# A change to a kernel

A Trainium2 kernel in raw Bass. Each change is traced through the code before it is run; then its result is given, and at the end why.

## The inputs

From the reference program:

~~~python
kernel_name = 'mk_cond_seq_d2_seqx_r4_29cc88'
~~~

The reference program's inputs, by name, type and shape:

~~~text
x: float32 [2, 1024, 288]
cond_1152: float32 [2, 288]
L0_cond_P: float32 [288, 64]
L0_cond_W: float32 [2016, 288]
L0_cond_b: float32 [2016]
L1_cond_qkv_w: float32 [288, 864]
L1_cond_qkv_b: float32 [864]
L1_cond_proj_w: float32 [288, 288]
L1_cond_proj_b: float32 [288]
L1_cond_fc1_w: float32 [288, 1152]
L1_cond_fc1_b: float32 [1152]
L1_cond_fc2_w: float32 [1152, 288]
L1_cond_fc2_b: float32 [288]
L1_cond_ada_w: float32 [288, 1728]
L1_cond_ada_b: float32 [1728]
~~~

## The kernel

This version passes the check below. Parts that the changes do not touch are left out, as marked.

~~~python
from contextlib import ExitStack
import concourse.bass as bass
from concourse import mybir
F32 = mybir.dt.float32
F16 = mybir.dt.float16
ALU = mybir.AluOpType
ACT = mybir.ActivationFunctionType
AX = mybir.AxisListType
B, T, D = 2, 1024, 288
R = 64
H, DH = 16, 18
MLP = 4 * D
P = 128
NT = B * T // P
CH = 512
NCH = B * T // CH
TPC = CH // P
BLK = ((0, 128), (128, 128), (256, 32))
NF = MLP // P
NSKEW = R * (R - 1) // 2
# ... lines 21 to 23 left out
FINE = 64.0
EPS = 1e-6
def build(nc, x, c, pmat, wskew, bskew, qkv_w, qkv_b, proj_w, proj_b, fc1_w, fc1_b, fc2_w, fc2_b, ada_w, ada_b, out):
    with ExitStack() as ctx:
        def sb(name, shape, dt=F32):
            return ctx.enter_context(nc.sbuf_tensor(name, shape, dt))
        def sem(name):
            return ctx.enter_context(nc.semaphore(name))
        psum = ctx.enter_context(nc.psum_tensor("psum", [P, 8, 512], F32))
        bank = [psum[:, i, :] for i in range(8)]
        X = sb("X", [P, NT, D])
# ... lines 35 to 37 left out
        ZT = big[:, 0:T]
        ROT = big[:, T:T + D].bitcast(F16).rearrange("p (s n) -> p s n", s=2)
        ZS = big[:, 5472:5472 + T].bitcast(F16).rearrange("p (s n) -> p s n", s=2)
        AD = big[:, T + D:T + 3 * D].rearrange("p (g n) -> p g n", g=2)
        ADA = big[:, o:o + 18 * D].rearrange("p (b n) -> p b n", b=3)
        o += 18 * D
        SW1 = big[:, o:o + 12 * D].rearrange("p (b n) -> p b n", b=3)
# ... lines 45 to 53 left out
        XT = big[:, 22528 - 3 * B * T:22528].rearrange("p (b t) -> p b t", b=3)
        stage = sb("stage", [P, 18 * D])
        SWQ = stage[:, 0:9 * D].rearrange("p (b n) -> p b n", b=3)
        SW2 = stage[:, 9 * D:18 * D].rearrange("p (b n) -> p b n", b=NF)
        WQ = sb("WQ", [P, 5, 3 * D], F16)
        WP = sb("WP", [P, B, 5, D], F16)
        W1 = sb("W1", [P, 5, MLP], F16)
        W2 = sb("W2", [P, 2, NF, D], F16)
        GATE = sb("GATE", [P, B, D])
        MOD = sb("MOD", [P, 4, 3, B])
# ... lines 64 to 69 left out
        def part(rows, *dims):
            n = 1
            for d in dims:
                n *= d
            a = scratch[0:rows, used[0]:used[0] + n]
            used[0] += n
            if len(dims) == 2:
                a = a.rearrange("p (a b) -> p a b", a=dims[0])
            if len(dims) == 3:
                a = a.rearrange("p (a b c) -> p a b c", a=dims[0], b=dims[1])
            return a
        VR = part(WROWS, 2, B, WTILES)
        BR = part(WROWS, WTILES)
# ... lines 83 to 88 stand in the diff
        PS = part(P, 3, R)
        PT2 = part(P, D)
        CT = part(P, 3, B)
        SC = part(P, 3, 3, B)
        GA = part(P, 2 * R + 2)
# ... lines 94 to 99 left out
        dg = part(R, 8)
        V2 = part(P, R)
        UP = part(R, B, R)
        NEGI = part(P, R)
        XX = part(P, 2 * R)
# ... lines 105 to 110 stand in the diff
        SC32 = scratch[:, o + 2 * D:o + 2 * D + 96].rearrange("p (b n) -> p b n", b=3)
        ST = sb("ST", [P, 2, 8, NT])
        MV = sb("MV", [P, 2, NT, 2])
        BN = sb("BN", [P, 2, 6])
        MX = sb("MX", [P, NCH, 64])
# ... lines 116 to 122 left out
        VGS = [big[:, 8192 + 2 * CH * i:8192 + 2 * CH * (i + 1)] for i in range(4)] + [scratch[:, 2 * CH * i:2 * CH * (i + 1)] for i in range(2)]
        VG = [v.rearrange("p (c g d) -> p c g d", c=2, g=16) for v in VGS]
        o += 2 * CH
        OT = [scratch[:, o + a_ * 5 * CH // 2:o + a_ * 5 * CH // 2 + CH] for a_ in range(2)]
        HT = scratch[:, o:o + 5 * CH].bitcast(F16).rearrange("p (a s n) -> p a s n", a=2, s=5)
# ... lines 128 to 130 left out
        HQ = stage[:, 0:4096].bitcast(F16).rearrange("p (a w h e c) -> p a w h e c", a=2, w=2, h=H, e=2)
# ... lines 132 to 142 left out
        vd = nc.dram_tensor("skew_entries", [B, NSKEW], F32, kind="Internal").ap()
        values_d = nc.dram_tensor("value_rows", [2 * NCH, 8, 2, 16, D], F32, kind="Internal").ap()
        in_p, in_c, in_w, in_br, in_ada, in_adab = (sem(n) for n in ("in_p", "in_c", "in_w", "in_br", "in_ada", "in_adab"))
        in_b2, x_bias = sem("in_b2"), sem("x_bias")
        in_wq, in_wp, in_w1, in_w2 = (sem(n) for n in ("in_wq", "in_wp", "in_w1", "in_w2"))
# ... lines 148 to 161 left out
        fill_ready, fill_done = sem("fill_ready"), sem("fill_done")
        skew_psum, skew_ready = sem("skew_psum"), sem("skew_ready")
        exp_psum, exp_sb = sem("exp_psum"), sem("exp_sb")
        diag, root, basis = sem("diag"), sem("root"), sem("basis")
        rot_psum, rot_sb, z_split = sem("rot_psum"), sem("rot_sb"), sem("z_split")
        delta_ready, x_rot = sem("delta_ready"), sem("x_rot")
        weights = sem("weights")
# ... lines 169 to 175 stand in the diff
        att_const = sem("att_const")
        col_ready, col_done = sem("col_ready"), sem("col_done")
        tail_ready, tail_act, tail_dve = sem("tail_ready"), sem("tail_act"), sem("tail_dve")
        v_copied = sem("v_copied")
        v_stored = [sem(f"v_stored{i}") for i in range(4)]
        v_in = [sem(f"v_in{i}") for i in range(2 * NCH)]
        mr_psum, mr_ready = sem("mr_psum"), sem("mr_ready")
# ... lines 183 to 185 left out
        pv_ready, o_sum, o_norm = (sem(n) for n in ("pv_ready", "o_sum", "o_norm"))
# ... lines 187 to 191 left out
        vg_clear, ot_ready, o_turned = sem("vg_clear"), sem("ot_ready"), sem("o_turned")
# ... lines 193 to 195 left out
        EXPM = bank[6]
        MISC = bank[7]
        TWOP, BELOW, IIP, ROTP = MISC[R:P, 0:R], MISC[:, 2 * R:3 * R + 2], bank[2][:, 0:2 * R], bank[5]
        UPPER, LOWER = slice(0, R), slice(R, P)
# ... lines 200 to 207 stand in the diff
        NFILL = FG + 5
# ... lines 209 to 228 stand in the diff
            n = B * (k - 7) if k < 12 else 5 + k - 7
            return range(n, min(n + (2 if k < 12 else 1), B * WTILES)) if k >= 7 else range(0)
        V_END = 33
        NEXP = 3 + SQUARINGS
        LAST = max(piece_at[-1] + 3, EXP_AT + NEXP + 3, R + 1)
# ... lines 234 to 239 left out
        def modulated(n):
            return n if n < NCH else n - NCH
        TRB = [bank[0], bank[1]]
        TR3 = [bank[0], bank[1], bank[4]]
        TR0 = [bank[0], bank[1], bank[7]]
        QB = [bank[7], bank[5], bank[6]]
        MXB, OB, PO = [bank[3], bank[4]], [bank[2], bank[7]], [bank[5], bank[6]]
# ... lines 247 to 251 left out
        NQ = 3 * TPC
        UB, CB = [bank[2], bank[5]], [bank[6], bank[7]]
        UNITS = 16 * B
        QSCALE = 8.0
        RANGE = 16.0
        MROW = 16.0
        MASK = (240.0, -60000.0)
        HALVES = 3 * DH
        MROWS = HALVES + 8
        jobs, slots = [], {}
        for pr in range(2 * NCH - 1):
# ... lines 263 to 265 left out
            if pr == 4:
                slots.setdefault(36, []).append(len(jobs))
                jobs.append(("max", 0))
        slots.setdefault(48, []).append(len(jobs))
        jobs.append(("max", 1))
        JOB = {j: i for i, j in enumerate(jobs)}
# ... lines 272 to 280 stand in the diff
        NSLOT = NQ * NCH + 1
        def unit(gu):
            n, i = divmod(gu, NQ)
            return n, i // 3, TILES[i // 3], i % 3
        def later(st):
# ... lines 286 to 289 left out
        def operand(s_, c_, w, g, rows):
            b, u = divmod(s_, 16)
            pr, v = divmod(4 * u + g, 16)
            at = 16 * P * pr + P * v
# ... lines 294 to 300 stand in the diff
            for b, (r0, n) in enumerate(BLK):
                sp.dma_start(PS[0:n, b, :], pmat[r0:r0 + n, :]).then_inc(in_p, 16)
            sp.wait_ge(ct_clear, 1)
            for b, (r0, n) in enumerate(BLK):
                sp.dma_start(CT[0:n, b, :], c[:, r0:r0 + n].rearrange("b p -> p b"), allow_slow_non_contiguous=True).then_inc(in_c, 16)
            sp.dma_start(BR, bskew.rearrange("(p t) -> p t", p=WROWS)).then_inc(in_br, 16)
            sp.dma_start(WL, wskew.rearrange("(p t) n -> p t n", p=WROWS)).then_inc(in_w, 16)
# ... lines 308 to 320 stand in the diff
                sp.dma_start(ADA[0:n, b, :], ada_w[r0:r0 + n, :]).then_inc(in_ada, 16)
            staged(proj_w, proj_b, SWP, in_wp)
            staged(fc1_w, fc1_b, SW1, in_w1)
            sp.dma_start(SW2, fc2_w.rearrange("(b p) n -> p b n", p=P)).then_inc(in_w2, 16)
            sp.wait_ge(v_all, 1)
            sp.dma_start(vd.rearrange("b (p t) -> p b t", p=WROWS), VR[:, 1]).then_inc(v_out_done, 16)
            sp.wait_ge(v_out_done, 16)
            sp.wait_ge(up_clear, 1)
            for i in range(0, R - 1, 2):
                at, rows = i * (2 * R - 1 - i) // 2, min(2, R - 1 - i)
                src = bass.AP(tensor=vd.tensor, offset=vd.offset + at, ap=[[R - 2 - i, rows], [NSKEW, B], [1, R - 1 - i]])
                sp.dma_start(UP[i:i + rows, :, i + 1:R], src, allow_slow_non_contiguous=True).then_inc(up_in, 16)
            sp.wait_ge(weights, 5)
            src = bass.AP(tensor=fc2_b.tensor, offset=fc2_b.offset, ap=[[0, P], [1, D]])
            sp.dma_start(B2ALL, src).then_inc(in_b2, 16)
            def store_values(pr, c_):
                k = 2 * pr + c_
                sp.wait_ge(v_copied, k + 1)
                dst = bass.AP(tensor=values_d.tensor, offset=values_d.offset + (2 * P * pr + 16 * c_) * D, ap=[[D, 16], [32 * D, 8], [1, D]])
                sp.dma_start(dst, SV[:, k % 4, :]).then_inc(v_stored[k % 4], 16)
            def spread_values(w):
                for c_ in range(2):
                    sp.wait_ge(v_stored[(2 * w + c_) % 4], 16 * (w // 2 + 1))
                if w < 6:
                    sp.wait_ge(vg_clear, 2 if w < 4 else 4)
                else:
# ... lines 347 to 353 stand in the diff
                else:
                    sp.wait_ge(mr_ready, n - 1)
                for c_ in range(2):
                    at = 32 * P * (n % 2)
                    row = QKT[n // 2][R * c_ + MROWS:R * c_ + MROWS + 1, 0, at:at + 32 * P]
                    sp.dma_start(row, MRT[32 * c_:32 * c_ + 32, n, :]).then_inc(max_in[n], 16)
# ... lines 360 to 378 left out
        def _(pool):
            steps = [0]
            def chain(ins):
                steps[0] += 1
                ins.then_inc(pool_step, 1)
                pool.wait_ge(pool_step, steps[0])
# ... lines 385 to 388 left out
            chain(pool.affine_select(out=ident[:, :], in_=ident[:, :], compare_op=ALU.not_equal, fill=1.0, base=0,
                                     pattern=[[-1, P]], channel_multiplier=1))
            for g in range(2):
                half = below[R * g:R * g + R, :]
                chain(pool.affine_select(out=half, in_=half, compare_op=ALU.is_gt, fill=0.0, base=LAG * g,
                                         pattern=[[-1, R + 2]], channel_multiplier=1))
# ... lines 395 to 406 left out
            chain(pool.tensor_copy(order.rearrange("p (v m) -> p v m", v=16), ident.rearrange("p (m v) -> p v m", m=8)))
            chain(pool.tensor_copy(ident16[:, :], ident[:, :]))
            pool.memset(MOD[:, :, :, :], 0.0).then_inc(consts, 1)
            pool.wait_ge(consts, 2)
            chain(pool.memset(lowrow[:, :], 0.0))
# ... lines 412 to 423 stand in the diff
                pool.tensor_tensor(dst[r, 4, :], src[r, 2, :], dst[r, 4, :], ALU.add).then_inc(weights, 1)
            pool.wait_ge(in_w2, 16)
            chain(pool.tensor_scalar(SW2, SW2, FINE, None, ALU.mult))
            chain(pool.tensor_copy(W2[:, 0], SW2))
            pool.tensor_tensor(W2[:, 1], SW2, W2[:, 0], ALU.subtract).then_inc(weights, 1)
# ... lines 429 to 434 stand in the diff
                chain(pool.tensor_scalar(HQ[:, a_, 0, :, e, HALVES:MROWS], hot, MASK[0], None, ALU.mult))
                chain(pool.tensor_scalar(HQ[:, a_, 1, :, e, HALVES:MROWS], hot, -MASK[1], MASK[1], ALU.mult, ALU.add))
# ... lines 437 to 453 stand in the diff
            pool.wait_ge(vg_clear, 2)
            pool.wait_ge(in_wp, 96)
            pool.wait_ge(fill_done, FG + 3)
            for b in range(B):
                r = slice(0, 98)
                chain(pool.tensor_tensor(WPG[:, 0:2, :], SWP[:, 0:2, :], GATE0[:, b, :].unsqueeze(1).broadcast_to([P, 2, D]), ALU.mult))
                chain(pool.tensor_copy(WP[:, b, 0:2, :], WPG[:, 0:2, :]))
                pool.tensor_tensor(WP[:, b, 2:4, :], WPG[:, 0:2, :], WP[:, b, 0:2, :], ALU.subtract).then_inc(folded, 1)
                chain(pool.tensor_tensor(WPG[r, 2, :], SWP[r, 2, :], GATE0[r, b, :], ALU.mult))
                chain(pool.tensor_copy(WP[r, b, 4, :], WPG[r, 2, :]))
# ... lines 464 to 474 stand in the diff
                chain(pool.tensor_scalar(GB2[:, b, :], GATE[:, b, :], FINE * FINE, None, ALU.mult))
                chain(pool.tensor_tensor(GB2[:, b, :], GB2[:, b, :], B2ALL, ALU.mult))
            for t in range(NT):
                pool.wait_ge(proj_mul, t + 1)
                pool.tensor_tensor(X[:, t, :], X[:, t, :], YT[:, t % 6, :], ALU.add).then_inc(x_mid, 1)
            for t in range(NT):
                pool.wait_ge(xn_main, TPC * (NCH + t // TPC) + t % TPC + 1)
                pool.wait_ge(g_low, NF * min(t // TPC + 1, TPC - 1) + 2 * (t % TPC) + 1)
                pool.tensor_tensor(X[:, t, :], X[:, t, :], GB2[:, t // 8, :], ALU.add).then_inc(x_bias, 1)
        @block.tensor
        def _(pe):
# ... lines 486 to 498 left out
            def filler(n, p_):
                f = FILL[n % 2]
                if p_ == 0 and n >= 2:
                    pe.wait_ge(fill_done, n - 1)
                if work[n] == "P'":
                    h, b = divmod(p_, 3)
                    r0, k = BLK[b]
                    mm = pe.matmul(f[R * h:R * h + R, r0:r0 + k], PS[0:k, b, :], ident[0:k, 0:k], start=True, stop=True)
                elif work[n] == "mod":
                    if p_ == 0:
# ... lines 509 to 514 stand in the diff
                        pe.wait_ge(in_adab, 32)
                        pe.wait_ge(silu, 1)
                    for j, v in enumerate(ADA_ROWS[int(work[n][-1])]):
                        o_, cols = f[32 * j:32 * j + 32, 0:D], slice(D * v, D * v + D)
# ... lines 519 to 521 left out
                        else:
                            bias = GATEB[:, j, :] if work[n] == "ada 1" else ADAB[:, cols]
# ... lines 524 to 557 left out
            def exp_step(n):
# ... lines 559 to 561 left out
                src = YY[:, n % 2, :]
                for h in range(2):
                    cols = slice(R * h, R * h + R)
# ... lines 565 to 569 left out
            for k in range(LAST):
# ... lines 571 to 580 left out
                if 0 <= j < R - 1:
                    if k == LAG:
                        pe.wait_ge(consts, 2)
                    pe.wait_ge(new, k + 2)
                    pe.matmul(out, NEGI[LOWER, j:j + 1].broadcast_to([R, R]), GA[LOWER, k:R + k + 1], start=False, stop=False)
                    pe.wait_ge(a_sign, j + 1)
                    pe.matmul(out, SG[LOWER, j:j + 1].broadcast_to([R, R]), GA[LOWER, k:R + k + 1],
# ... lines 588 to 594 stand in the diff
                if 0 <= k - EXP_AT - 2 < NEXP:
                    exp_step(k - EXP_AT - 2)
                for i, (n, p_) in enumerate(pieces):
                    if piece_at[i] == k:
# ... lines 599 to 657 left out
            def turn(n, blocks=(0, 1, 2)):
                attended = NCH <= n < 2 * NCH
                if attended:
                    pe.wait_ge(o_norm, 8 * ((n - NCH) // 2 + 1))
                for b in blocks:
                    r0, k = BLK[b]
                    idx = 3 * n + b
# ... lines 665 to 670 stand in the diff
                        cols = slice(P * j, P * j + P)
                        rows = 96 if b == 2 else P
                        if b == 0 and not attended:
                            pe.wait_ge(xn_main, TPC * modulated(n) + j + 1)
                        if b == 2 and not attended:
                            pe.wait_ge(xn_ready, modulated(n) + 1)
# ... lines 677 to 689 left out
            def maxima(s_):
                if s_ % 4 == 0 and s_ < UNITS - 4:
                    pe.wait_ge(col_done, JOB[(s_ // 4, 1, 3)] + 1)
                if s_ == UNITS - 4:
                    pe.wait_ge(tail_act, 4)
                    pe.wait_ge(tail_dve, 4)
                if s_ == 0:
                    pe.wait_ge(x_rot, NT)
# ... lines 698 to 706 stand in the diff
                return pe.transpose(out[0:64, 0:P], MX[:, n, :], ident[:, :])
            def turn_heads(out, pr, w, q):
                pe.wait_ge(qk_low, lows(6 * pr + 3 + w))
                for hh in range(4):
# ... lines 711 to 713 left out
            def job(i):
                if i == 0:
                    pe.wait_ge(att_const, TPC)
                    pe.wait_ge(fill_done, NFILL)
                if i >= 2:
                    pe.wait_ge(col_done, i - 1)
# ... lines 720 to 722 left out
            def tail_job(i):
                if i < 2:
                    pe.wait_ge(col_done, len(jobs) + i - 1)
                elif i % 2:
                    pe.wait_ge(tail_dve, i // 2)
                else:
                    pe.wait_ge(tail_act, i // 2)
                turn_heads(CB[i % 2], *TAIL[i]).then_inc(tail_ready, 1)
            def qkv(gu):
                n, i, a, w = unit(gu)
                if gu % NQ == 0:
# ... lines 734 to 747 stand in the diff
            for t, parts in ((0, slice(0, 2)), (1, slice(0, 2)), (0, slice(2, 3)), (1, slice(2, 3)), (2, slice(0, 3)), (3, slice(0, 3))):
                delta(t, parts)
            for _ in range(3):
                clock(PIV[1], ident[:, :], 2 * P)
# ... lines 752 to 784 left out
            def values(s_):
                w, q = divmod(s_, 4)
                pe.wait_ge(exp_done, s_ + 1)
                if q == 0:
                    pe.wait_ge(v_in[w], 128)
                for c_ in range(2):
                    if q == 0 and w:
                        pe.wait_ge(ot_ready, 2 * w + c_ - 1)
                    for g in range(4):
                        mm = pe.matmul(PO[c_][32 * g:32 * g + 32, P * q:P * q + P], VG[w % 6][:, c_, 4 * q + g, :],
                                       E[:, s_ % 2, c_, P * g:P * g + P], start=True, stop=True)
                mm.then_inc(pv_ready, 1)
            def turn_values(w):
                if w == 1:
                    pe.wait_ge(mr_ready, 1)
                if w:
                    pe.wait_ge(o_norm, 2 * w)
                for c_ in range(2):
                    pe.wait_ge(ot_ready, 2 * w + c_ + 1)
                    for q in range(4):
                        mm = pe.transpose(OB[c_][:, P * q:P * q + P], OT[c_][:, P * q:P * q + P], ident[:, :])
# ... lines 806 to 808 left out
            pe.wait_ge(cast_done, 3 * NCH)
            scores(0)
            pe.wait_ge(tail_act, 4)
            pe.wait_ge(tail_dve, 4)
            pe.wait_ge(qk_low, lows(NQ * NCH - 1))
            pe.wait_ge(v_copied, NT)
            for st in range(UNITS + 3):
                if 1 <= st < UNITS:
                    scores(st)
                for s_ in later(st):
                    maxima(s_)
# ... lines 820 to 831 stand in the diff
                    t = TPC * (n - NCH) + j
                    if t >= 3:
                        pe.wait_ge(proj_mul, t - 2)
                    for p_, (a_, w_, r) in enumerate(PARTS):
                        if j == 0 and p_ == 6:
                            pe.wait_ge(split_done, 3 * n + 3)
# ... lines 838 to 843 left out
            def fc1(n):
                pe.wait_ge(split_done, 3 * n + 2)
                if n == 2 * NCH:
                    pe.wait_ge(weights, 4)
                for m in range(NF):
                    if m in TURN1_AT.get(n, ()):
                        turn(n + 1, (TURN1_AT[n].index(m),))
                    idx = NF * (n - 2 * NCH) + m
# ... lines 852 to 860 left out
            def fc2(n, j):
# ... lines 862 to 868 left out
                cols = slice(P * j, P * j + P)
# ... lines 870 to 880 left out
        def _(act):
            act.wait_ge(in_c, 48)
            act.activation(SC[:, 0], CT[:, :, :], ACT.Exp, scale=-1.0).then_inc(silu_e, 1)
            def fill_out(n):
                act.wait_ge(fill_ready, n + 1)
                f = FILL[n % 2] if n <= FG else MISC
                if n > FG:
                    g, b = divmod(n - FG - 1, 2)
                    if n == FG + 1:
                        act.wait_ge(weights, 4)
                    cp = act.mul(GATE[:, b, :], f[:, 0:D], 1.0 / (FINE * FINE)) if g else act.mul(GATE0[:, b, :], f[:, 0:D], FINE)
                elif work[n] == "P'":
                    cp = act.copy(PT2[:, :], f[:, 0:D])
# ... lines 894 to 905 stand in the diff
                    cp = act.copy(AD[0:rows, g, :], f[0:rows, 0:D])
                else:
                    i, b = work[n]
                    if b < 3:
                        k = BLK[b][1]
                        cp = act.copy(XT[0:k, b, CH * i:CH * i + CH], f[0:k, :])
                    else:
                        act.wait_ge(v_all, 1)
                        cp = act.mul(ZT[:, CH * i:CH * i + CH], f[:, :], 1.0 / RANGE)
                cp.then_inc(fill_done, 1)
            for k in range(LAST + 1):
                if k < R - 1:
                    act.wait_ge(piv_inv, k + 1)
                    act.activation(RHO[:, k:k + 1], RI[UPPER, k:k + 1], ACT.Sqrt, scale=1.0).then_inc(rho_ready, 1)
# ... lines 920 to 937 left out
            def turn_out(n, l, blocks=(0, 1, 2)):
                if 2 <= n < NCH:
                    act.wait_ge(qk_ready, NQ * (n - 1))
# ... lines 941 to 946 left out
                for b in blocks:
                    idx = 3 * n + b
                    act.wait_ge(tr_ready, idx + 1)
                    rows = 96 if b == 2 else P
                    batch = (n % NCH) // 2
                    src, high = (TR3[b] if l is None else TR0[b] if n == 0 else TRB[idx % 2])[0:rows, :], HT[0:rows, n % 2, 4 if b == 2 else b, :]
# ... lines 953 to 958 stand in the diff
                    for dst, s_ in ((full, t32_ready), (high, cast_done)):
                        act.activation(dst, src, ACT.Identity, scale=MOD[0:rows, 2 * l + 1, b, batch:batch + 1],
                                       bias=MOD[0:rows, 2 * l, b, batch:batch + 1]).then_inc(s_, 1)
            def high(gu):
                n, i, a, w = unit(gu)
                pr, e = 2 * n + i // 2, i % 2
                act.wait_ge(qk_ready, gu + 1)
                if w == 2:
# ... lines 967 to 969 left out
                    act.mul(SV[:, k % 4, :], UB[gu % 2][:, 0:D], 1.0 / (FINE * FINE)).then_inc(v_copied, 1)
# ... lines 971 to 975 left out
                src = UB[gu % 2][:, 0:D].rearrange("p (h d) -> p h d", h=H)
                dst = HQ[:, pr % 2, w, :, e, 0:HALVES].rearrange("p h (s d) -> p h s d", s=3)
                act.mul(dst[:, :, 0:2, :] if w else dst[:, :, 0:3:2, :], src.unsqueeze(2).broadcast_to([P, H, 2, DH]),
                        QSCALE / (FINE * FINE)).then_inc(qk_high, 1)
            def job_out(i):
                act.wait_ge(col_ready, i + 1)
                src = CB[i % 2]
                if jobs[i][0] == "max":
                    act.mul(MRT[:, jobs[i][1], :], src[0:64, 0:P], 1.0 / MROW).then_inc(col_done, 1)
                    return
# ... lines 986 to 995 stand in the diff
            norm_root(0)
            turn_out(0, 0)
            for gu in range(NSLOT):
                n, m = divmod(gu, NQ)
# ... lines 1000 to 1015 left out
            def exponentials(s_):
                act.wait_ge(s_ready, s_ + 1)
                if s_ >= 2:
                    act.wait_ge(pv_ready, s_ - 1)
                act.activation(E[:, s_ % 2, :, :], psum[:, 3:5, :] if s_ > PAIRED and s_ % 2 else psum[:, 0:2, :], ACT.Exp, scale=DH ** -0.5 / (QSCALE * QSCALE)).then_inc(exp_done, 1)
            def values_out(w):
                act.wait_ge(pv_ready, 4 * w + 4)
# ... lines 1023 to 1029 stand in the diff
                    exponentials(st)
                if st in ROWS_LATER:
                    act.wait_ge(mr_psum, ROWS_LATER[st] - 1)
                    act.mul(MRT[:, ROWS_LATER[st], :], ROWS_BANK[st][0:64, 0:P], 1.0 / MROW).then_inc(mr_ready, 1)
# ... lines 1034 to 1036 left out
            def product_out(t):
# ... lines 1038 to 1040 left out
                act.mul(YT[:, t % 6, :], QB[t % 3][:, 0:D], 1.0 / (FINE * FINE)).then_inc(proj_mul, 1)
# ... lines 1042 to 1053 left out
            def gelu(n):
                for m in range(NF):
# ... lines 1056 to 1059 left out
                    idx = NF * (n - 2 * NCH) + m
# ... lines 1061 to 1067 left out
        def _(dve):
# ... lines 1069 to 1094 left out
            def exp_out(n):
                dst = YY[:, (n + 1) % 2, :]
# ... lines 1097 to 1162 left out
            def stat(l, t):
                idx = NT * l + t
# ... lines 1165 to 1188 left out
            def source(n, l, tiles=range(TPC)):
                if 2 <= n < NCH or n >= 2 * NCH + 2:
                    dve.wait_ge(tr_ready, 3 * n - 3)
                for j in tiles:
                    t = TPC * (n % NCH) + j
                    dve.tensor_scalar(XN[:, n % 2, j, 0:D], X[:, t, :], MV[:, l, t, 0:1], ST[:, l, 6, t:t + 1],
                                      ALU.subtract, ALU.mult).then_inc(xn_main, 1)
                if tiles[-1] < TPC - 1:
                    return
                dve.wait_ge(xn_main, TPC * (modulated(n) + 1))
                dve.tensor_copy(XN[:, n % 2, :, D:DX].rearrange("p t (a c) -> p t a c", a=2),
                                XN[:, n % 2, :, D - 32:D].unsqueeze(2).broadcast_to([P, TPC, 2, 32])).then_inc(xn_ready, 1)
            def split(n, blocks=(0, 1, 2)):
                for b in blocks:
                    idx = 3 * n + b
                    dve.wait_ge(cast_done, idx + 1)
                    rows = slice(32, 64) if b == 2 else slice(0, P)
                    low = HT[rows, n % 2, 4 if b == 2 else 2 + b, :]
                    high = HT[rows, n % 2, 4 if b == 2 else b, :]
# ... lines 1208 to 1221 stand in the diff
                dve.tensor_tensor(X[:, t, :], FILL[t % 2][:, 0:D], X[:, t, :], ALU.add).then_inc(x_rot, 1)
                if not measured:
                    return
# ... lines 1225 to 1228 left out
                    dve.wait_ge(x_rot, t + 1)
                    stat(0, t)
            for t in range(TPC):
                dve.wait_ge(delta_ready, t + 1)
# ... lines 1233 to 1239 stand in the diff
            split(0, (0, 1))
            rotated(TPC + 2, False)
            split(0, (2,))
            rotated(TPC + 3, False)
            dve.wait_ge(x_rot, TPC + 3)
            stat(0, TPC + 1)
            def low(gu):
# ... lines 1247 to 1251 left out
                src = UB[gu % 2][:, 0:D].rearrange("p (h d) -> p h d", h=H)
                rows = HQ[:, pr % 2, w, :, e]
# ... lines 1254 to 1256 left out
            for gu in range(NSLOT):
# ... lines 1258 to 1275 left out
                if n + 2 < NCH:
                    if m == 2 * TPC:
                        norm_var(n + 2)
                    if m == 2 * TPC + 1:
                        norm_scales(n + 2)
                    if m in (2 * TPC + 2, 2 * TPC + 3):
# ... lines 1282 to 1288 stand in the diff
                n, q = divmod(w, 2)
                b = n // 2
                if w == 0:
                    dve.wait_ge(weights, 5)
                    dve.wait_ge(tail_ready, 8)
                for c_ in range(2):
                    i = 2 * w + c_
                    dve.wait_ge(o_turned, i + 1)
                    if w:
                        dve.wait_ge(o_norm, i - 1)
                    po = OB[c_].rearrange("p (g d) -> p g d", g=16)
                    dve.reciprocal(RD[:, w % 2, c_, :], po[:, :, DH]).then_inc(o_sum, 1)
                    dve.wait_ge(o_sum, i + 1)
                    dve.tensor_tensor(AO[:, b, :, :, TPC * (n % 2) + 2 * c_ + q, :],
                                      po[:, :, 0:DH].rearrange("p (a e) d -> p a e d", e=2),
                                      RD[:, w % 2, c_, :].rearrange("p (a e) -> p a e", e=2).unsqueeze(3).broadcast_to([P, 8, 2, DH]),
                                      ALU.mult).then_inc(o_norm, 1)
            def values_out(w):
# ... lines 1307 to 1313 stand in the diff
                if st >= DVE_AT and st % 4 == 0:
                    values_out(st // 4 - 1)
                if st >= 4 and st % 4 == 2:
                    normalise(st // 4 - 1)
            dve.wait_ge(o_norm, UNITS // 2)
# ... lines 1319 to 1341 left out
            def gelu_split(n):
                c_ = n - 2 * NCH
                for m in range(NF):
# ... lines 1345 to 1349 left out
                    idx = NF * c_ + m
# ... lines 1351 to 1397 left out
~~~

## The check

Each version is built for the chip and then run in the instruction-level simulator with its race detector on. The run must end, and the outputs must be finite and agree with the reference within bounds. A version can fail by a data race, a semaphore race, a deadlock, NaN or inf, wrong values, a read of memory that it has not written, or a refusal by the build. The simulator fills memory that was never written with NaN and refuses most reads of bytes that still belong to an earlier tile.

## Change 1, to the kernel above

~~~diff
--- before.py
+++ after.py
@@ -83,6 +83,7 @@
         ADAB = part(1, 6 * D)
         below = part(P, R + 2)
         lowrow = sb("lowrow", [P, 1])
+        batchrow = sb("batchrow", [P, B])
         primed = sb("primed", [P, 1])
         TWO = part(R, R)
         II = part(P, P)
@@ -105,6 +106,8 @@
         YY = part(P, 2, 2 * R)
         T1 = part(P, R)
         NTs = part(P, R)
+        SHT = part(P, 3, 4)
+        SH = part(P, 3 * D)
         o = 4 * 2112
         assert used[0] <= o
         GATEB = scratch[0:1, o:o + 2 * D].rearrange("p (g n) -> p g n", g=2)
@@ -169,7 +172,7 @@
         folded = sem("folded")
         mod_part = sem("mod_part")
         bn_s, stats, root2, scales = sem("bn_s"), sem("stats"), sem("root2"), sem("scales")
-        ht_ones = sem("ht_ones")
+        ht_ones, shift_cols, bias_rows = sem("ht_ones"), sem("shift_cols"), sem("bias_rows")
         xn_ready, tr_ready, t32_ready, cast_done, split_done = (
             sem(n) for n in ("xn_ready", "tr_ready", "t32_ready", "cast_done", "split_done"))
         qk_ready, qk_high, qk_low = sem("qk_ready"), sem("qk_high"), sem("qk_low")
@@ -200,8 +203,8 @@
         XB = [bank[2], bank[3], bank[7], bank[4]]
         BRP = SPREAD[1][0:WROWS, D:D + WTILES]
         work = ["P'", (0, 0), (0, 1), (0, 2), (2, 0), (2, 1), (2, 2), (1, 0), (1, 1), (1, 2), (3, 0), (3, 1), (3, 2),
-                "ada 0", "ada 1", (0, 3), (1, 3), "mod"]
-        A_STEP = {"P'": 3, "ada 0": 1, "mod": 2, "ada 1": 1}
+                "ada 0", "ada 1", "mod", "shift 0", (0, 3), (1, 3), "shift 1", "shift 2"]
+        A_STEP = {"P'": 3, "ada 0": 1, "mod": 3, "ada 1": 1, "shift 0": 1, "shift 1": 1, "shift 2": 1}
         ZT_AT = 34
         ADA_ROWS = ((0, 1, 3, 4), (2, 5))
         FG = len(work) - 1
@@ -209,20 +212,22 @@
         XDONE = [work.index((i + 2, 2)) + 1 for i in range(2)]
         pieces = []
         for n, w in enumerate(work):
-            pieces += [(n, p_) for p_ in range({"P'": 6, "mod": 3}.get(w, 4 if w[0] == "a" else 6 if w[1] == 3 else 4))]
+            pieces += [(n, p_) for p_ in range({"P'": 6, "mod": 3}.get(w, 3 if w[0] == "s" else 4 if w[0] == "a" else 6 if w[1] == 3 else 4))]
         last_piece = {n: i for i, (n, _) in enumerate(pieces)}
         ROWS_AT = 4
         PRELUDE, KEEP, SHORT, THIN = 2, 320, 192, 96
         LAG = 2
         EXP_AT = 44
-        piece_at, k, short, thin = [], 7, set(range(ROWS_AT, ROWS_AT + 3)), set()
+        piece_at, k, short, thin, silent = [], 7, set(range(ROWS_AT, ROWS_AT + 3)), set(), set()
         for n, w in enumerate(work):
-            zt = w in ((0, 3), (1, 3))
+            zt, shift = w in ((0, 3), (1, 3)), w[0] == "s"
             each = 1 if zt else A_STEP.get(w, 4)
             if zt:
                 k = max(k, ZT_AT)
+            if w == "shift 0":
+                k += 1
             mine = [k + i // each for i in range(sum(1 for m, _ in pieces if m == n))]
-            (thin if zt else short).update(mine)
+            (thin if zt else silent if shift else short).update(mine)
             piece_at += mine
             k = mine[-1] + 1
         def skew_now(k):
@@ -272,9 +277,9 @@
         TAIL = [(2 * NCH - 1, k % 2, k // 2) for k in range(8)]
         assert len(jobs) % 2 == 0
         AHEAD = {24 + 3 * s_ // 2: s_ for s_ in range(16)}
-        LATER = {st: 1 for st in range(16)}
-        ROWS_LATER, ROWS_BANK = {8: 2, 16: 3}, {8: OB[0], 16: MXB[0]}
-        PAIRED = 18
+        LATER = {st: 2 for st in range(8)}
+        ROWS_LATER, ROWS_BANK = {5: 2, 9: 3}, {5: OB[0], 9: MXB[0]}
+        PAIRED = 11
         DVE_AT = 17
         GATE_AT = 1
         EXP_TABLE_AT = 2 * NQ + 1
@@ -294,7 +299,11 @@
             return QKT[b][R * c_:R * c_ + rows, w, at:at + P]
         def columns(pr, w, q):
             dst = QKT[pr // NCH][:, w, 16 * P * (pr % NCH):16 * P * (pr % NCH + 1)]
-            return dst.rearrange("p (v h m) -> p h v m", v=16, h=H)[:, 4 * q:4 * q + 4]
+            return dst.rearrange("p (v h m) -> p h v m", v=32, h=H)[:, 4 * q:4 * q + 4]
+        def by_row(a):
+            return a.rearrange("p (q h f m) -> p q f h m", q=4, h=H, f=2)
+        def by_tile(a):
+            return a.rearrange("p (q f h m) -> p q f h m", q=4, f=2, h=H)
         block = ctx.enter_context(nc.Block())
         @block.sync
         def _(sp):
@@ -308,13 +317,13 @@
             for i in (0, 2, 1, 3):
                 b, a = divmod(TPC * i, 8)
                 sp.dma_start(X[:, TPC * i:TPC * i + TPC, :], x[b].rearrange("(p a) d -> p a d", a=8)[:, a:a + TPC, :]).then_inc(in_x[i], 16)
-            def staged(w, bias, dst, s_):
+            def staged(w, bias, dst, s_, copies=2):
                 sp.dma_start(dst[:, 0:2, :], w[0:2 * P, :].rearrange("(b p) n -> p b n", p=P)).then_inc(s_, 16)
                 for g in range(3):
                     sp.dma_start(dst[32 * g:32 * g + 32, 2, :], w[2 * P:D, :]).then_inc(s_, 16)
-                for g in range(2):
+                for g in range(copies):
                     sp.dma_start(dst[96 + g:97 + g, 2, :], bias.rearrange("(a n) -> a n", a=1)).then_inc(s_, 16)
-            staged(qkv_w, qkv_b, SWQ, in_wq)
+            staged(qkv_w, qkv_b, SWQ, in_wq, 2 * B)
             sp.dma_start(ADAB[:, :], ada_b.rearrange("(a n) -> a n", a=1)).then_inc(in_adab, 16)
             sp.dma_start(GATEB[:, :, :], ada_b.rearrange("(a g v n) -> a g v n", a=1, g=2, v=3)[:, :, 2, :]).then_inc(in_adab, 16)
             for b, (r0, n) in enumerate(BLK):
@@ -347,7 +356,7 @@
                     sp.wait_ge(pv_ready, 4 * (w - 6) + 4)
                 for m in range(8):
                     src = bass.AP(tensor=values_d.tensor, offset=values_d.offset + (2 * P * w + 32 * m) * D, ap=[[DH, H], [D, 32], [1, DH]])
-                    sp.dma_start(VGS[w % 6].rearrange("p (g d) -> p g d", d=32)[m:P:8, :, 0:DH], src).then_inc(v_in[w], 16)
+                    sp.dma_start(VGS[w % 6].rearrange("p (g d) -> p g d", d=32)[R * (m // 4) + m % 4:R * (m // 4) + R:4, :, 0:DH], src).then_inc(v_in[w], 16)
             def max_row(n):
                 if n < 2:
                     sp.wait_ge(col_done, JOB[("max", n)] + 1)
@@ -412,12 +421,18 @@
             chain(pool.memset(lowrow[64:P, :], -1.0))
             chain(pool.affine_select(out=lowrow[96:P, :], in_=lowrow[96:P, :], compare_op=ALU.not_equal, fill=0.0, base=0,
                                      pattern=[[0, 1]], channel_multiplier=1))
-            for src, dst, n, s_ in ((SWQ, WQ, 3 * D, in_wq), (SW1, W1, MLP, in_w1)):
-                pool.wait_ge(s_, 96)
+            chain(pool.affine_select(out=lowrow[96:P, :], in_=lowrow[96:P, :], compare_op=ALU.not_equal, fill=0.0, base=-2,
+                                     pattern=[[0, 1]], channel_multiplier=1))
+            chain(pool.memset(batchrow[:, :], 0.0))
+            for b in range(B):
+                for g in range(2):
+                    chain(pool.affine_select(out=batchrow[96:P, b:b + 1], in_=batchrow[96:P, b:b + 1], compare_op=ALU.not_equal, fill=FINE,
+                                             base=-2 * b - g, pattern=[[0, 1]], channel_multiplier=1))
+            for src, dst, n, s_, r in ((SWQ, WQ, 3 * D, in_wq, slice(0, 96)), (SW1, W1, MLP, in_w1, slice(0, 98))):
+                pool.wait_ge(s_, 128 if dst is WQ else 96)
                 chain(pool.tensor_scalar(src[:, 0:2, :], src[:, 0:2, :], FINE, None, ALU.mult))
                 chain(pool.tensor_copy(dst[:, 0:2, :], src[:, 0:2, :]))
                 pool.tensor_tensor(dst[:, 2:4, :], src[:, 0:2, :], dst[:, 0:2, :], ALU.subtract).then_inc(weights, 1)
-                r = slice(0, 98)
                 chain(pool.tensor_scalar(src[r, 2, :], src[r, 2, :], FINE, None, ALU.mult))
                 chain(pool.tensor_copy(dst[r, 4, :], src[r, 2, :]))
                 chain(pool.tensor_scalar(dst[r, 4, :], dst[r, 4, :], lowrow[r, :], None, ALU.mult))
@@ -429,6 +444,20 @@
             chain(pool.tensor_copy(TOK, ident[:, 0:8]))
             for j in range(1, 16):
                 chain(pool.tensor_tensor(TOK, TOK, ident[:, 8 * j:8 * j + 8], ALU.add))
+            for i in range(2):
+                cols = slice(CH * i, CH * i + CH)
+                pool.wait_ge(fill_done, work.index((i, 3)) + 1)
+                chain(pool.tensor_copy(ZS[:, 0, cols], ZT[:, cols]))
+                pool.tensor_tensor(ZS[:, 1, cols], ZT[:, cols], ZS[:, 0, cols], ALU.subtract).then_inc(z_split, 1)
+                pool.wait_ge(z_split, i + 1)
+            pool.wait_ge(fill_done, FG + 1)
+            rows = slice(96, 96 + 2 * B)
+            chain(pool.tensor_scalar(SWQ[rows, 2, :], SWQ[rows, 2, :], FINE, None, ALU.mult))
+            chain(pool.tensor_tensor(SWQ[rows, 2, :], SWQ[rows, 2, :], SH[rows, :], ALU.add))
+            chain(pool.tensor_copy(WQ[rows, 4, :], SWQ[rows, 2, :]))
+            chain(pool.tensor_scalar(WQ[rows, 4, :], WQ[rows, 4, :], lowrow[rows, :], None, ALU.mult))
+            pool.tensor_tensor(WQ[rows, 4, :], WQ[rows, 4, :], SWQ[rows, 2, :], ALU.add).then_inc(bias_rows, 1)
+            pool.wait_ge(bias_rows, 1)
             for i in range(TPC):
                 a_, e = divmod(i, 2)
                 hot = TOK.unsqueeze(1).broadcast_to([P, H, 8])
@@ -437,17 +466,13 @@
                 chain(pool.memset(HQ[:, a_, 0, :, e, MROWS:R], 0.0))
                 pool.memset(HQ[:, a_, 1, :, e, MROWS:R], MROW).then_inc(att_const, 1)
                 pool.wait_ge(att_const, i + 1)
-            for i in range(2):
-                cols = slice(CH * i, CH * i + CH)
-                pool.wait_ge(fill_done, work.index((i, 3)) + 1)
-                chain(pool.tensor_copy(ZS[:, 0, cols], ZT[:, cols]))
-                pool.tensor_tensor(ZS[:, 1, cols], ZT[:, cols], ZS[:, 0, cols], ALU.subtract).then_inc(z_split, 1)
-                pool.wait_ge(z_split, i + 1)
+            def ones_rows(n):
+                b = n // 2 if n < NCH else 0
+                pool.tensor_copy(HT[96:P, n % 2, 4, :], batchrow[96:P, b:b + 1].broadcast_to([32, CH])).then_inc(ht_ones, 1)
+                pool.wait_ge(ht_ones, n + 1)
             pool.wait_ge(rot_psum, 3)
-            for a_ in range(2):
-                pool.memset(HT[96:P, a_, 4, :], FINE).then_inc(ht_ones, 1)
-                pool.wait_ge(ht_ones, a_ + 1)
-            pool.wait_ge(fill_done, FG + 1)
+            for n in range(2):
+                ones_rows(n)
             pool.memset(big[:, 8192:12288], 0.0).then_inc(vg_clear, 1)
             pool.wait_ge(vg_clear, 1)
             pool.memset(big[:, 8192:12288].rearrange("p (g d) -> p g d", d=32)[:, :, DH:DH + 1], 1.0).then_inc(vg_clear, 1)
@@ -464,11 +489,16 @@
                 chain(pool.tensor_scalar(WP[r, b, 4, :], WP[r, b, 4, :], lowrow[r, :], None, ALU.mult))
                 pool.tensor_tensor(WP[r, b, 4, :], WPG[r, 2, :], WP[r, b, 4, :], ALU.add).then_inc(folded, 1)
                 pool.wait_ge(folded, 2 * b + 2)
+            for n in range(2, NCH + 1):
+                pool.wait_ge(qk_ready, NQ * (n - 1))
+                ones_rows(n)
             pool.wait_ge(split_done, 3 * NCH)
             pool.memset(scratch[:, 0:4 * CH], 0.0).then_inc(vg_clear, 1)
             pool.wait_ge(vg_clear, 3)
             pool.memset(scratch[:, 0:4 * CH].rearrange("p (g d) -> p g d", d=32)[:, :, DH:DH + 1], 1.0).then_inc(vg_clear, 1)
             pool.wait_ge(vg_clear, 4)
+            pool.wait_ge(qk_ready, NQ * NCH)
+            ones_rows(NCH + 1)
             pool.wait_ge(in_b2, 16)
             pool.wait_ge(fill_done, NFILL)
             for b in range(B):
@@ -509,6 +539,12 @@
                         pe.wait_ge(fill_done, work.index("ada 0") + 1)
                     r0, k = BLK[p_]
                     mm = pe.transpose(f[0:k, P * p_:P * p_ + P], AD[:, 0, r0:r0 + k], ident[:, :])
+                elif work[n][0] == "s":
+                    w, k = int(work[n][-1]), BLK[p_][1]
+                    if w + p_ == 0:
+                        pe.wait_ge(shift_cols, 2)
+                        pe.wait_ge(weights, 2)
+                    mm = pe.matmul(f[96:100, 0:D], SHT[0:k, p_, :], SWQ[0:k, p_, D * w:D * w + D], start=(p_ == 0), stop=(p_ == 2))
                 elif work[n][0] == "a":
                     if p_ == 0:
                         pe.wait_ge(in_ada, 48)
@@ -588,7 +624,9 @@
                               start=False, stop=True).then_inc(a_row, 1)
                 if k < R:
                     out = EXPM if k < EXP_AT else SPREAD[1]
-                    if k in short or k in thin:
+                    if k in silent:
+                        pass
+                    elif k in short or k in thin:
                         clock(out[0:32, :], ident[:, 0:32], SHORT if k in short else THIN)
                     else:
                         clock(out, ident[:, :], KEEP)
@@ -665,6 +703,8 @@
                     f = TR3[b] if attended else TR0[b] if n == 0 else TRB[idx % 2]
                     if NCH < n < 2 * NCH or idx in (6 * NCH, 6 * NCH + 1):
                         pe.wait_ge(split_done, idx - 2)
+                    elif 0 < n < NCH:
+                        pe.wait_ge(split_done, idx - 1)
                     elif idx > 2 and n != NCH:
                         pe.wait_ge(cast_done, idx - 1)
                     for j in range(TPC):
@@ -698,9 +738,11 @@
                 else:
                     pe.wait_ge(mx_used, s_)
                 for g in range(4):
-                    for c_ in range(2):
-                        mm = pe.matmul(MXB[c_][:, P * g:P * g + P], operand(s_, c_, 0, g, MROWS), operand(s_, c_, 1, g, MROWS),
-                                       start=True, stop=True)
+                    for f in range(2):
+                        for c_ in range(2):
+                            tile = slice(R * f, R * f + R)
+                            mm = pe.matmul(MXB[c_][tile, R * g:R * g + R], operand(s_, c_, 0, g, MROWS)[:, tile],
+                                           operand(s_, c_, 1, g, MROWS)[:, tile], start=True, stop=True)
                 mm.then_inc(mx_ready, 1)
             def max_turn(out, n):
                 pe.wait_ge(mx_used, 8 * (n + 1))
@@ -734,14 +776,18 @@
                     pe.wait_ge(split_done, 3 * n + 2)
                     if n == 0:
                         pe.wait_ge(weights, 2)
-                        pe.wait_ge(ht_ones, 2)
+                    pe.wait_ge(ht_ones, max(n + 1, 2))
                 if gu >= 2 and w == 1:
                     pe.wait_ge(v_copied, gu // 3)
                 elif gu >= 2:
                     pe.wait_ge(qk_low, lows(gu - 2))
                 for p_, (a_, w_, r) in enumerate(PARTS):
+                    if gu == 0 and p_ == 6:
+                        pe.wait_ge(bias_rows, 1)
                     if gu % NQ == 0 and p_ == 6:
                         pe.wait_ge(split_done, 3 * n + 3)
+                    if p_ == 6:
+                        r = 96 + 2 * B
                     mm = pe.matmul(UB[gu % 2][:, 0:D], HT[0:r, n % 2, a_, P * a:P * a + P], WQ[0:r, w_, D * w:D * w + D],
                                    start=(p_ == 0), stop=(p_ == 6))
                 mm.then_inc(qk_ready, 1)
@@ -820,12 +866,13 @@
                 if 1 <= st <= UNITS:
                     values(st - 1)
                 if st in ROWS_LATER:
-                    pe.wait_ge(o_norm, 2)
                     max_turn(ROWS_BANK[st], ROWS_LATER[st]).then_inc(mr_psum, 1)
                 if st >= 4 and st % 4 == 2:
                     turn_values(st // 4 - 1)
             def project(n):
                 pe.wait_ge(split_done, 3 * n + 2)
+                if n < NCH + 2:
+                    pe.wait_ge(ht_ones, n + 1)
                 if n == NCH:
                     pe.wait_ge(folded, 2 * B)
                 for j in range(TPC):
@@ -894,12 +941,19 @@
                 elif work[n] == "mod":
                     act.wait_ge(consts, 2)
                     fv = f[:, 0:3 * P].rearrange("p (m v b) -> p v m b", m=3, v=4)[:, :, :, 0:B]
+                    for rows, m in ((slice(0, P), slice(0, 2)), (slice(0, 32), slice(2, 3))):
+                        for e in range(2):
+                            cp = act.activation(SHT[rows, m, e:4:2], fv[rows, 0, m, :], ACT.Copy, scale=FINE)
+                        cp.then_inc(shift_cols, 1)
                     for q in range(2):
                         cp = act.activation(MOD[:, q:4:2, 0:2, :], fv[:, q:4:2, 0:2, :], ACT.Copy, scale=FINE, bias=FINE * q)
                         for rep in range(3):
                             cp = act.activation(MOD[32 * rep:32 * rep + 32, q:4:2, 2, :], fv[0:32, q:4:2, 2, :], ACT.Copy, scale=FINE, bias=FINE * q)
                             if rep < 2 or q == 0:
                                 cp.then_inc(mod_part, 1)
+                elif work[n][0] == "s":
+                    w = int(work[n][-1])
+                    cp = act.activation(SH[96:P, D * w:D * w + D], f[96:P, 0:D], ACT.Copy, scale=1.0 / FINE)
                 elif work[n][0] == "a":
                     g = int(work[n][-1])
                     rows = 32 * len(ADA_ROWS[g])
@@ -953,6 +1007,9 @@
                     if l is None:
                         act.mul(high, src, FINE).then_inc(cast_done, 1)
                         continue
+                    if l == 0:
+                        act.activation(high, src, ACT.Copy, scale=MOD[0:rows, 1, b, batch:batch + 1]).then_inc(cast_done, 1)
+                        continue
                     if idx >= 2:
                         act.wait_ge(split_done, idx - 1)
                     full = T32[0:rows, idx % 2, :]
@@ -986,10 +1043,10 @@
                 if jobs[i][0] == NCH:
                     act.wait_ge(x_rot, NT)
                     act.wait_ge(folded, 2 * B)
-                act.copy(columns(*jobs[i]), src.rearrange("p (h v m) -> p h v m", h=4, v=16)).then_inc(col_done, 1)
+                act.copy(columns(*jobs[i]), src.rearrange("p (h v m) -> p h v m", h=4, v=32)).then_inc(col_done, 1)
             def tail_out(i):
                 act.wait_ge(tail_ready, i + 1)
-                act.copy(columns(*TAIL[i]), CB[i % 2].rearrange("p (h v m) -> p h v m", h=4, v=16)).then_inc(tail_act, 1)
+                act.copy(columns(*TAIL[i]), CB[i % 2].rearrange("p (h v m) -> p h v m", h=4, v=32)).then_inc(tail_act, 1)
             for t in range(TPC):
                 act.wait_ge(bn_s, 2 * t + 1)
                 act.copy(X[:, t, :], XB[t][:, 0:D]).then_inc(x_rot, 1)
@@ -1023,7 +1080,7 @@
                 if w >= 1:
                     act.wait_ge(o_turned, 2 * w)
                 for c_ in range(2):
-                    act.copy(OT[c_], PO[c_]).then_inc(ot_ready, 1)
+                    act.copy(by_row(OT[c_]), by_tile(PO[c_])).then_inc(ot_ready, 1)
             act.wait_ge(folded, 2 * B)
             for st in range(UNITS + 1):
                 if st < UNITS:
@@ -1208,14 +1265,18 @@
                     if NCH <= n < 2 * NCH:
                         dve.scalar_tensor_tensor(out=low, in0=TR3[b][rows, :], scalar=FINE, in1=high,
                                                  op0=ALU.mult, op1=ALU.subtract).then_inc(split_done, 1)
+                    elif n < NCH:
+                        src = (TR0[b] if n == 0 else TRB[idx % 2])[rows, :]
+                        dve.scalar_tensor_tensor(out=low, in0=src, scalar=MOD[rows, 1, b, n // 2:n // 2 + 1], in1=high,
+                                                 op0=ALU.mult, op1=ALU.subtract).then_inc(split_done, 1)
                     else:
-                        dve.wait_ge(t32_ready, 3 * modulated(n) + b + 1)
+                        dve.wait_ge(t32_ready, 3 * (n - 2 * NCH) + b + 1)
                         dve.tensor_tensor(low, T32[rows, idx % 2, :], high, ALU.subtract).then_inc(split_done, 1)
             def maximum(s_):
                 dve.wait_ge(mx_ready, s_ + 1)
                 n, u = divmod(s_, 8)
                 dve.tensor_reduce(MX[:, n, :].rearrange("p (c g) -> p c g", c=2)[:, :, 4 * u:4 * u + 4],
-                                  psum[:, 3:5, :].rearrange("p a (g c) -> p a g c", g=4), AX.X, ALU.max,
+                                  psum[:, 3:5, 0:4 * R].rearrange("p a (g c) -> p a g c", g=4), AX.X, ALU.max,
                                   negate=True).then_inc(mx_used, 1)
             def rotated(t, measured=True):
                 dve.wait_ge(delta_ready, t + 1)
@@ -1233,7 +1294,7 @@
                 stat(0, t)
             norm_var(0)
             norm_scales(0)
-            dve.wait_ge(fill_done, FG + 1)
+            dve.wait_ge(bias_rows, 1)
             source(0, 0)
             for t in range(TPC, TPC + 2):
                 rotated(t, t > TPC)
@@ -1282,7 +1343,7 @@
                         source(n + 2, 0, (range(0, 2), range(2, 4))[m % 2])
             def tail_out(i):
                 dve.wait_ge(tail_ready, i + 1)
-                dve.tensor_copy(columns(*TAIL[i]), CB[i % 2].rearrange("p (h v m) -> p h v m", h=4, v=16)).then_inc(tail_dve, 1)
+                dve.tensor_copy(columns(*TAIL[i]), CB[i % 2].rearrange("p (h v m) -> p h v m", h=4, v=32)).then_inc(tail_dve, 1)
             for i in range(1, 8, 2):
                 tail_out(i)
             def normalise(w):
@@ -1307,7 +1368,7 @@
                 dve.wait_ge(pv_ready, 4 * w + 4)
                 dve.wait_ge(o_turned, 2 * w)
                 for c_ in range(2):
-                    dve.tensor_copy(OT[c_], PO[c_]).then_inc(ot_ready, 1)
+                    dve.tensor_copy(by_row(OT[c_]), by_tile(PO[c_])).then_inc(ot_ready, 1)
             for st in range(UNITS + 3):
                 for s_ in later(st):
                     maximum(s_)
~~~

### Trace

**Step 1, the hunks.**
- New `batchrow`, `SHT`, `SH`; semaphores `shift_cols`, `bias_rows`.
- `work` gains "shift 0/1/2" and moves "mod"; `silent` steps drop the clock matmul.
- `LATER`, `ROWS_LATER`, `ROWS_BANK`, `PAIRED` move the last maxima and row transposes earlier.
- `columns` uses v=32; `by_row`/`by_tile` added; value scatter re-indexed.
- `staged` gets `copies`: four bias rows in `SWQ`.
- Pool: `lowrow`, `batchrow`, `WQ` rows 0:96, late bias rows, z_split moved earlier, `ones_rows`.
- PE: shift matmuls, split_done wait in `turn`, 64-wide maxima, qkv waits, `o_norm` wait removed before `max_turn`, ht_ones wait in `project`.
- ACT: `SHT`, `SH`, l=0 cast by Copy; DVE: split from PSUM, 64-wide max.

**Step 2, space.** `SHT` and `SH` add 12+864 words to `scratch` before `assert used[0] <= o`. Several `part` calls are left out, so that total cannot be formed.

**Step 3, bias rows.** `staged` issues 1+3+4 DMAs, so 128 matches `128 if dst is WQ`. `lowrow` rows 96..99 become 0,-1,0,-1, giving high, low, high, low. `batchrow[:, b]` is FINE at rows 96+2b and 97+2b. `SHT[rows, m, e:4:2]` places batch 0 in columns 0,1 and batch 1 in 2,3, matching output rows 96..99. Scale: FINE·shift times FINE·w, divided by FINE, plus FINE·bias; against the FINE in HT this is FINE². The values agree.

**Step 4, does the shift filler deadlock?** Steps by hand: P' 7-8, twelve tuples 9-20, ada 0 21-24, ada 1 25-28, mod 29, shift 0 31-33, (0,3) 34-39, (1,3) 40-45, shift 1 46-48, shift 2 49-51. Shift 0 needs mod's ACT output two steps after its matmuls. The tuple fillers already wait `fill_done` for work n-2, also two steps back, so `k += 1` supplies the same lag. `weights` 2 comes from Pool, whose printed path there waits only on loads.

**Step 5, unwritten PSUM?** ACT copies `f[96:P, 0:D]` while PE writes rows 96:100. FILL[0] was covered by P' on 128 rows, FILL[1] by tuple (0,0) on 128 rows. The PSUM page says a first matmul clears bits, not data, so old finite values remain; only rows 96:100 of `SH` are used.

**Step 6, SWQ, HQ and HT lifetimes.** HQ overlaps SWQ in `stage`, but the HQ fills now follow `pool.wait_ge(bias_rows, 1)`, itself after all shift fills. `ones_rows(2)` waits `qk_ready` 12, `ones_rows(4)` waits 36, and `ones_rows(5)` waits 48: each is the last reader of that slot. qkv gu=24 waits `ht_ones` 3, gu=36 waits 4, project(4) waits 5. The rows sit in s=4; OT occupies s=0,1 only. This closes.

**Step 7, split reading PSUM.** DVE now reads TRB after `cast_done`. idx 3 uses bank 1, whose previous owner idx 1 is covered by `split_done` 2; idx 5 waits 4, which covers idx 3. `scores(0)` waits `cast_done`, not `split_done`, yet the last qkv group waited `split_done` 12 at p_ 6, so banks 0,1 are free. `t32_ready` is rebased to n-2·NCH, and l=0 no longer increments it.

**Step 8, token layout.** Column = 64·(2v+f)+4h+m, where token is 8v+4f+m. The DMA target `R * (m // 4) + m % 4` with step 4 matches it. The maxima output rows R·f are the same positions, and the mask already excludes the other tile. `by_row` writes q·128+8h+4f+m, the former order. The row tiles c_=0,1 go to separate banks 3 and 4. `by_row` has four free dims; the SBUF page names a 4-D layout, but the Trainium skill does not give ACTIVATE's own limit, so a small doubt remains.

**Step 9, the moved row transposes.** Sixteen remaining maxima at two per step: st 0..7, so units 16-23 are done by st 3 and 24-31 by st 7. `max_turn` at st 5 waits `mx_used` 24, at st 9 waits 32. Both are reachable. For st 9, bank 3 is next used by odd scores above 11, that is 13, with ACT several steps past its copy.

Now bank 2 at st 5. PE writes `OB[0]` = bank 2 and increments `mr_psum`. ACT reads it at its st 5, after `exponentials(5)`: `act.mul(MRT[...], ROWS_BANK[st][0:64, 0:P], ...).then_inc(mr_ready, 1)`. The next PE write to bank 2 is `turn_values`, run at `st >= 4 and st % 4 == 2`: st 6 with w=0.

Question: what holds `turn_values(0)` until that ACT read is over? Its guard is `if w == 1: pe.wait_ge(mr_ready, 1)`, written when the transpose sat at st 8, between w=0 and w=1. For w=0 it is skipped, and `if w:` skips `o_norm` too. What remains is `pe.wait_ge(ot_ready, 2 * w + c_ + 1)`, values 1 and 2.

**Step 10, can ot_ready imply the read?** ACT's call of `values_out(0)` lies in left-out lines. It needs `pv_ready` 4, supplied by PE at st 4. The printed evidence puts it at st 4: DVE takes over at `st % 4 == 0` with `values_out(st // 4 - 1)`, first at 20 for w=4, and ACT's loop runs to `UNITS + 1`, whose extra trip is st 32, again a multiple of four. So the two OT copies precede the st 5 mul, and `ot_ready` 2 says nothing about it.

Among the other PE waits before the transposes, `values(5)` waits `exp_done` 6, which ACT raises just before the mul, and the maxima of st 6 wait on DVE's `mx_used`. Neither covers the mul. PE may therefore write bank 2, partitions 0:128, columns 0:512, while ACT reads partitions 0:64, columns 0:128. The PSUM page counts that pair as a bank collision.

**Step 11, the rest.** Removing `pe.wait_ge(o_norm, 2)` is harmless at st 5, since OB is not yet in use, and the st 9 transpose uses bank 3. The removed Pool `fill_done` wait reappears earlier.

**Step 12, forecast.** The folded shift and the re-tiling hold together on the printed lines. The fault found is the stale `w == 1` guard: the row-2 transpose moved before `turn_values(0)`, leaving ACT's read of bank 2 unordered against PE's transposes at st 6. The four-dim copy ranks lower. The expected outcome is a data race on PSUM bank 2, depending on the left-out ACT call being at st 4.

Verdict before the run: it fails with a data race (chance of passing: 27 in 100).

### Result

The version failed with a data race.

~~~text
PsumBankConflict: PSUM bank conflict (core 0): PE WRITE(psum) and the earlier Activation READ(psum) both use PSUM bank 2, partitions 0-31, and nothing orders them: the earlier instruction is Activation instruction #307 and engine PE is only synchronized with Activation instructions through #306.
Prior Instruction I-5539 : ACT Activation wait:S[mr_psum]>=1 out=[dt.float16@MRT_set+256:[[512, 64], [1, 128]]] in=[dt.float32@psum_set+1024:[[4096, 64], [1, 128]], 0, 0.0625, 0] func=ActivationFunctionType.Identity  update:S[mr_ready]++1
Current Instruction I-3083 :  PE Matmult wait:S[ot_ready]>=1 out=[dt.float32@psum_set+1024:[[4096, 128], [1, 128]]] in=[dt.float32@ident_set:[[128, 128], [1, 128]], dt.float32@scratch_set+3840:[[9320, 128], [1, 128]]] start_tensor_calc=True stop_tensor_calc=True is_transpose=True tile_size=(128, 128) tile_position=(0, 0) 
~~~

## Trying a fix

Steps 9 and 10 found this. Activation #307 is the `act.mul` after `mr_psum` 1, and the PE Matmult on `ot_ready` 1 is `turn_values(0)`. PE's knowledge stops at #306. The guard on `mr_ready` 1 must apply at `w == 0`.

~~~diff
--- before.py
+++ after.py
@@ -842,5 +842,5 @@
                 mm.then_inc(pv_ready, 1)
             def turn_values(w):
-                if w == 1:
+                if w == 0:
                     pe.wait_ge(mr_ready, 1)
                 if w:
~~~

PE now waits for the `MRT` copy's own increment before its first transpose into bank 2. ACT reaches that copy after `exponentials(5)`, whose inputs PE supplied earlier, so no cycle appears. The transpose at st 9 uses bank 3, next needed by scores at 13, whose left-out waits likely cover it. The remaining risk is a fault hidden behind this one: the `by_row` copy, the token layout, a left-out wait or the scratch lifetimes. Chance of passing: 79 in 100.

The patched version failed with a data race.

~~~text
PsumBankConflict: PSUM bank conflict (core 0): Activation READ(psum) and the earlier PE WRITE(psum) both use PSUM bank 0, partitions 0-31, and nothing orders them: the earlier instruction is PE instruction #1950 and engine Activation is only synchronized with PE instructions through #1935. Two engines may not access one 2048-byte PSUM bank within the same 32-partition quadrant at the same time, reads included and whether or not their bytes overlap (here partitions 0-127 on PE and 0-127 on Activation): the bank is one single-ported RAM per partition and the hardware does not arbitrate. On trn2 the NEFF runs to completion and NRT reports TRAINIUM_NC_ERROR_TYPE_PSUM_COLLISION (NRT_EXEC_COMPLETED_WITH_ERR, code 1004), a colliding read can return corrupted data and a colliding Activation or DVE write is mostly dropped; measured for every pairing of a PE write, an Activation read or write and a DVE read or write in one block, clean across quadrants and across banks. Order the two with a semaphore wait, or put them on different banks. (neuron-cc's scheduler fences such pairs, in a pass conc
~~~

### A second try, on top of the first

The bank 2 fault is gone and another that it hid shows. The message, cut at its end, says ACT reads bank 0 synchronized only through PE #1935, while PE #1950 has already written it. In `exponentials`, units up to `PAIRED` and every even unit use banks 0 and 1. With 11, units 11 and 12 share them, so `scores(12)` must wait for unit 11's `exp_done`. If #1935 ends `scores(11)`, the eight matmuls of `values(10)` reach #1943, and #1950 falls within `scores(12)`. The left-out guard likely relaxes to `s_ - 1` for any unit above `PAIRED`, sound only when `PAIRED` is even, as 18 was. The change's `PAIRED = 11` set it off. A repair can put unit 12 under the strict wait; 12 does so with every unit's banks unchanged.

~~~diff
--- before.py
+++ after.py
@@ -280,5 +280,5 @@
         LATER = {st: 2 for st in range(8)}
         ROWS_LATER, ROWS_BANK = {5: 2, 9: 3}, {5: OB[0], 9: MXB[0]}
-        PAIRED = 11
+        PAIRED = 12
         DVE_AT = 17
         GATE_AT = 1
~~~

With 12, unit 12 falls under the strict wait, and unit 13 is still the first in banks 3 and 4. Its relaxed wait for `exp_done` 12 also covers ACT's row copy from bank 3 at st 9. Unit 14 then needs only unit 12 done. The exact guard is left out, so its form is inferred from the instruction numbers. A later fault, such as `by_row` or the output layout, could still show. Chance of passing: 85 in 100.

The patched version passed the check.

The last run confirms that both races are gone and that `by_row` and the layout pass; the patched version was not run on a chip. The form of the guard in `scores` stays a guess at left-out lines. Both patches cure: unit 12 needs unit 11's banks, so the wait adds no excess order, and only the value 11 is given up. `PAIRED = 12` was not run without the first patch. The left-out guard could be mended instead.

## Why change 1 failed

The deciding rule is in the PSUM page of the Trainium skill: accesses by PE and ACT to one bank and quadrant must be ordered. By that page a chip raises `PSUM_COLLISION` and may return wrong data if the two overlap; the row could also be overwritten before it is read (not run).

Before the change the row-2 transpose came at st 8, between `turn_values(0)` at st 6 and `turn_values(1)` at st 10, so the guard at `w == 1` stood before the next writer of bank 2.

The second fault falls under the same rule. A score bank pair may be overwritten only after the exponential of the last unit in that pair. After the first unit in banks 3 and 4, the pairs alternate and that unit is two back; before it, the unit is one back. That first unit has no earlier unit in its pair; it must follow the maxima and the row copy that used banks 3 and 4. `PAIRED = 18` was even, so the unit after it was odd and took the other pair. After an odd value the next unit is even and stays in banks 0 and 1. The run fits a left-out guard that relaxes there.

The trace in hindsight. The forecast of a data race on bank 2 was right, and steps 9 and 10 decided it. Step 10 rested on the left-out ACT call of `values_out`; the result supports its inference, since `ot_ready` did not order the read.

The trace missed the second race. Step 1 lists `PAIRED` and step 9 uses it for bank 3, but no step asks what orders unit 12 after unit 11 in banks 0 and 1. The first race hid this one.

One side remark is false. Step 4 says Pool's printed path to `weights` 2 "waits only on loads"; it also has `pool.wait_ge(consts, 2)` and the `pool_step` waits. No deadlock followed.

Step 5 used a left-out `FILL` definition. The four-dim copy doubted in step 8 stays in the patched version, so the simulator accepts it; the chip is not settled.

To carry over. When a PSUM read is moved to an earlier loop step, find again the next access by another engine to that bank and quadrant, here a write by PE, and check that a guard keyed to a fixed iteration, such as `if w == 1`, still stands before it. When a threshold that switches bank pairs is moved, find which unit last used the banks of the first unit past it, and check that the wait covers that unit; where the pair goes by odd and even, the parity of the threshold decides this.
